# A change to a kernel

A Trainium2 kernel in raw Bass. Each change is traced through the code before it is run; then its result is given, and at the end why.

## The inputs

From the reference program:

~~~python
kernel_name = 'mk_decoder_postln_d1_seqx_r4_29a81e'
~~~

The reference program's inputs, by name, type and shape:

~~~text
x: float32 [2, 512, 1024]
pos_BxS: int32 [2, 512]
ctx_1024: float32 [2, 1024, 256]
L0_attn_Wq: float32 [1024, 1024]
L0_attn_bq: float32 [1024]
L0_attn_Wk: float32 [1024, 1024]
L0_attn_bk: float32 [1024]
L0_attn_Wv: float32 [1024, 1024]
L0_attn_bv: float32 [1024]
L0_attn_Wo: float32 [1024, 1024]
L0_attn_bo: float32 [1024]
L0_xattn_attn_read_w: float32 [256, 3, 4]
L0_xattn_attn_read_g: float32 [768]
L0_xattn_attn_read_b: float32 [768]
L0_xattn_qkv_w: float32 [3, 256, 256]
L0_xattn_attn_wod_w: float32 [264, 256]
L0_xattn_attn_wab_w: float32 [112, 256]
L0_xattn_attn_wab_b: float32 [112]
L0_xattn_attn_du_w: float32 [256, 8]
L0_xattn_attn_du_b: float32 [256]
L0_xattn_mlp_read_w: float32 [256, 2, 4]
L0_xattn_mlp_read_g: float32 [512]
L0_xattn_mlp_read_b: float32 [512]
L0_xattn_mlp_wod_w: float32 [264, 1024]
L0_xattn_mlp_wab_w: float32 [112, 1024]
L0_xattn_mlp_wab_b: float32 [112]
L0_xattn_mlp_du_w: float32 [256, 8]
L0_xattn_mlp_du_b: float32 [256]
L0_ffn_w_gate: int32 [2752, 1024]
L0_ffn_s_gate: float32 [2752]
L0_ffn_w_up: int32 [2752, 1024]
L0_ffn_s_up: float32 [2752]
L0_ffn_w_down: int32 [1024, 2752]
L0_ffn_s_down: float32 [1024]
~~~

## The kernel

This version passes the check below. Parts that the changes do not touch are left out, as marked.

~~~python
from contextlib import ExitStack
import numpy as np
import concourse.bass as bass
from concourse import mybir
F32 = mybir.dt.float32
F32R = mybir.dt.float32r
BF16 = mybir.dt.bfloat16
I32 = mybir.dt.int32
ALU = mybir.AluOpType
ACT = mybir.ActivationFunctionType
AX_X = mybir.AxisListType.X
P = 128
TOK = 1024
SEQ = 512
D = 1024
KC = D // P
NT = TOK // P
# ... lines 18 to 22 left out
SELF_GROUPS = D // P
# ... lines 24 to 36 left out
RING = 2
FAR = 3.0e38
class Chain:
    def __init__(self, eng, sem, per_turn):
        self.eng, self.sem, self.per_turn, self.start, self.n = eng, sem, per_turn, 0, 0
    def turn(self, i):
        self.start, self.n = i * self.per_turn, 0
    def __call__(self, ins):
        self.n += 1
        ins.then_inc(self.sem, 1)
        self.eng.wait_ge(self.sem, self.start + self.n)
    def full(self):
        assert self.n == self.per_turn, f"{self.n} instructions in a turn, {self.per_turn} said"
# ... lines 50 to 67 left out
def attention_buffers(sb, ps, sem, tag):
# ... lines 69 to 71 left out
    A.shift = sb(f"{tag}_shift", [P, RING, H4], F32)
# ... lines 73 to 160 left out
def exponentials(act, A, g, s, heads):
    n = (s % QB + 1) * P
    for j in heads:
        act.wait_ge(A.shift_ready, g * H4 * UNITS + H4 * s + j + 1)
        act.activation(A.probs[:, s % RING, j, 0:n], A.S[:, j, 0:n], ACT.Exp,
                       bias=A.shift[:, s % RING, j:j + 1], scale=-1.0,
                       accum_out=A.sums[:, s % RING, j:j + 1]).then_inc(A.exp_done, 1)
def extrema(dve, A, C, s, heads, scale):
    n = (s % QB + 1) * P
    stand(dve, A.waits_met)
    for j in heads:
        dve.tensor_tensor_reduce(A.S[:, j, 0:n], A.S[:, j, 0:n], C.causal[:, SEQ - n:SEQ], -scale, FAR,
                                 ALU.add, ALU.min,
                                 accum_out=A.shift[:, s % RING, j:j + 1]).then_inc(A.shift_ready, 1)
PAIRS = ((0, 1), (2, 3))
def fused_tensor(pe, A, Q, before, C, g, ended=False, alone_from=UNITS, beside=nothing, inputs_ready=nothing,
                 values_ready=nothing):
# ... lines 178 to 213 left out
def fused_vector(dve, A, C, g, r, scale, out_hi, out_lo, out_free, ended=False, alone_from=UNITS,
                 beside=nothing):
# ... lines 216 to 255 left out
def fused_norm(pool, A, g, u):
    n = (u % QB + 1) * P
    for pair in range(2):
        pool.wait_ge(A.inverse_ready, g * 2 * UNITS + 2 * u + pair + 1)
        for j in PAIRS[pair]:
            p = A.probs[:, u % RING, j, 0:n]
            last = pool.tensor_tensor(p, p, A.inverse[:, u % RING, j:j + 1].broadcast_to((P, n)), ALU.mult)
        last.then_inc(A.probs_ready, 1)
def cross_tensor(pe, A, Q, before, C, g, ended=False):
# ... lines 265 to 298 left out
def cross_vector(dve, A, C, g, out, ended=False):
    for s in range(PV_LAG if ended else UNITS):
# ... lines 301 to 308 left out
        if at := behind(g, s, PV_LAG):
# ... lines 310 to 312 left out
            dve.tensor_tensor(out[:, go, u * P:(u + 1) * P], A.ON[u % RING][:, 0, :], A.inverse_t[:, u % RING, :],
                              ALU.mult).then_inc(A.normed, 1)
def cross_spread(pool, A, C, g, u):
    pool.wait_ge(A.exp_done, g * H4 * UNITS + H4 * u + H4)
    pool.tensor_tensor(A.inverse[:, u % RING, :], A.sums[:, u % RING, :], C.minus_one[:, :],
                       ALU.pow).then_inc(A.inverse_ready, 1)
# ... lines 319 to 321 left out
    pool.tensor_tensor(A.spread[:, u % RING, :, :], each, C.one[:, :, :], ALU.mult).then_inc(A.spread_ready, 1)
def constants(nc, sb, sem):
    C = Constants()
    C.ident = sb("ident", [P, P], F32)
    C.causal = sb("causal", [P, SEQ], F32)
    C.half = sb("minus_half", [P, 4], F32)
    C.eps = sb("eps", [P, 4], F32)
    C.one = sb("ones_of_heads", [P, H4, 32], F32)
    C.minus_one = sb("minus_one_of_heads", [P, H4], F32)
    made = sem("constants_made")
    with nc.Block() as block:
        @block.gpsimd
        def _(pool):
# ... lines 335 to 337 left out
            pool.memset(C.eps[:, :], EPS).then_inc(made, 1)
# ... lines 339 to 350 left out
def rope_buffers(sb):
# ... lines 352 to 354 left out
    R.pos_i, R.pos = sb("pos_i", [P, NT], I32), sb("pos", [P, NT], F32)
    R.angle, R.turns = sb("angle", [P, NT, R.nf], F32), sb("turns", [P, NT, R.nf], F32)
    return R
def rope_angles(dve, R, loaded, order, reduced):
# ... lines 359 to 363 left out
    chain = Chain(dve, order, 0)
    dve.wait_ge(loaded, 16)
    chain(dve.tensor_copy(R.pos[:, :], R.pos_i[:, :]))
    for f in range(R.nf):
        chain(dve.tensor_scalar(ang[:, :, f], R.pos[:, :], float(inv[f]), None, ALU.mult))
    for table, quarter in ((R.cos, 0.25), (R.sin, 0.0)):
        chain(dve.tensor_scalar(k[:, :, :], ang[:, :, :], float(1 / (2 * np.pi)), quarter, ALU.mult, ALU.add))
        chain(dve.tensor_scalar(k[:, :, :], k[:, :, :], magic, None, ALU.add))
        chain(dve.tensor_scalar(k[:, :, :], k[:, :, :], magic, None, ALU.subtract))
        src = ang
        for part in turn_parts:
            chain(dve.scalar_tensor_tensor(table[:, :, :], k[:, :, :], -part, src[:, :, :], ALU.mult, ALU.add))
            src = table
        chain(dve.tensor_scalar(table[:, :, :], table[:, :, :], float(2 * np.pi) * quarter, None, ALU.add))
        chain(dve.tensor_scalar(table[:, :, :], table[:, :, :], 3.1415925, -3.1415925, ALU.min, ALU.max))
# ... lines 379 to 386 left out
    for half in range(2):
# ... lines 388 to 398 left out
class NextRead:
    RAW = 5
    def __init__(self, sb, keep_sem):
        self.raw = sb("raw_weights", [P, self.RAW, D + 4], F32)
# ... lines 403 to 405 left out
    def raw_of(self, c):
        return self.raw[:, c % self.RAW, 0:D]
    def tile(self, c):
        return self.raw[:, c, 0:D]
# ... lines 410 to 427 left out
class WriteInputs:
    def __init__(self, sb):
# ... lines 430 to 434 left out
        self.ctx_w = sb("ctx_w", [P, 2, 2, D], F32)
        self.norm_w = sb("gamma_beta2", [P, 2, 2, 2], F32)
        self.x1 = [sb(f"x1_pair{p}", [P, 2, D], F32) for p in range(NT // 2)]
def self_attention(nc, mem, sem, C, X, scratch, rope, kept):
    scale = (D // 32) ** -0.5
    with ExitStack() as ctx:
        sb, ps = mem(ctx)
# ... lines 442 to 446 left out
        bias = sb("bias", [P, 3], F32)
# ... lines 448 to 472 left out
        LAST = SELF_GROUPS - 1
# ... lines 474 to 476 left out
        def has_next(g, more):
            return not isinstance(g, int) or g + more <= LAST
# ... lines 479 to 481 left out
        with nc.Block() as block:
            @block.sync
            def _(sp):
                for x in (*stored_hi, *stored_lo):
                    sp.sem_inc(x, 16)
                sp.dma_start(wraw[:, OF_PRODUCT[0], 0:D + 1], X["wqkv"][0, OF_PRODUCT[0]]
# ... lines 488 to 490 left out
                for m in OF_PRODUCT[1:]:
                    sp.dma_start(wraw[:, m, 0:D + 1], X["wqkv"][0, m]).then_inc(w_loaded[m], 16)
                sp.dma_start(rope.pos_i[:, :], X["pos"]).then_inc(pos_loaded, 16)
                def load_w(p):
                    for n, m in enumerate(OF_PRODUCT):
                        sp.wait_ge(w_split, 3 * (p - 1) + n + 1)
                        stand(sp, sp_waits_met)
                        sp.dma_start(wraw[:, m, 0:D + 1], X["wqkv"][p, m]).then_inc(w_loaded[m], 16)
# ... lines 499 to 533 left out
            def _(pool):
                def lower(n, p):
                    m = OF_PRODUCT[n]
                    raw = wraw[:, m, 0:D].rearrange("p (c n) -> p c n", c=KC)
# ... lines 538 to 606 left out
            def _(act):
                def upper(n, p):
# ... lines 609 to 612 left out
                    act.copy(bias[:, m:m + 1], wraw[:, m, D:D + 1])
                    act.copy(wh[:, m], wraw[:, m, 0:D].rearrange("p (c n) -> p c n", c=KC)).then_inc(w_hi, 1)
                def beside(p, r, step):
# ... lines 616 to 618 left out
                    if kind == "product" and piece == pieces - 1:
# ... lines 620 to 626 left out
                        act.activation(to, bank[:, :], ACT.Identity, bias=bias[:, m:m + 1]).then_inc(proj_out, 1)
# ... lines 628 to 692 left out
def rstd_of(pool, C, out, var, n, order, done):
    order(pool.tensor_tensor(out, var, C.eps[:, 0:n], ALU.add))
    pool.tensor_tensor(out, out, C.half[:, 0:n], ALU.pow).then_inc(done, 1)
# ... lines 696 to 704 left out
def cross_read(nc, mem, sem, C, X, scratch, cos, sin, kept, H):
    with ExitStack() as ctx:
        sb, ps = mem(ctx)
        RAW, NEAR = kept.RAW, H.NEAR
        woh, wol = sb("woh", [P, KC, D], F32R), sb("wol", [P, KC, D], F32R)
# ... lines 710 to 712 left out
        bo = sb("bo", [P, D], F32)
# ... lines 714 to 717 left out
        x_t = [kept.x, sb("x_t1", [P, D], F32)[:, :]]
# ... lines 719 to 729 left out
        stats, mv = two("stats", [P, 2, 6], F32), two("mv", [P, 2], F32)
        stats3, mv3 = two("stats3", [P, 3, 6], F32), two("mv3", [P, 2, 3], F32)
        rstd, rstd3 = two("rstd", [P, 1], F32), two("rstd3", [P, 3], F32)
        Wo, T = ps("Wo", [P, D], F32), ps("T2", [P, KC, P], F32)
        R, QKV = ps("R", [P, 2, SEQ], F32), ps("QKV", [P, 2, SEQ], F32)
        spare = Wo[:, :].rearrange("p (c t) -> p c t", c=KC)
# ... lines 736 to 741 left out
        names = ("wo_done", "xb_ready", "stats_ready", "rstd_ready", "x1_ready", "x1_turned", "x1_lifted",
# ... lines 743 to 750 left out
        pool_order, pool_order3, waits_met = sem("r_pool_order"), sem("r_pool_order3"), sem("r_dve_waits_met")
        with nc.Block() as block:
# ... lines 753 to 795 left out
            def _(pe):
# ... lines 797 to 810 left out
                def step(s, r, active):
# ... lines 812 to 817 left out
                    if active(1) and not active(0):
                        turn_x1(s, r, spare)
# ... lines 820 to 864 left out
            def _(act):
# ... lines 866 to 871 left out
                def step(s, r, active):
                    if active(1) and not active(0):
                        act.wait_ge(E["x1_turned"], s - 1 + 1)
                        act.copy(xt_t[(r - 1) % 2], spare).then_inc(E["x1_lifted"], 1)
                    if active(3):
# ... lines 877 to 880 left out
                        act.activation(q_signed[:, :, :], T[:, 0:4, :], ACT.Identity, scale=sign[:, 0:1])
# ... lines 882 to 886 left out
                    if active(2):
# ... lines 888 to 890 left out
                        for c in range(6):
                            last = act.activation(ynt[r % 2][:, c, :], T[:, c, :], ACT.Identity,
                                                  scale=gamma_beta[:, 0, c:c + 1], bias=gamma_beta[:, 1, c:c + 1])
# ... lines 894 to 899 left out
            def _(dve):
                dve.sem_inc(qk_lo_ready, 2)
                chain = Chain(dve, sign_order, 0)
                chain(dve.tensor_reduce(parity[:, :], C.ident[:, :].rearrange("p (k two) -> p two k", two=2),
                                        AX_X, ALU.add))
                chain(dve.tensor_scalar(parity[:, :], parity[:, :], 0.25, None, ALU.mult))
# ... lines 906 to 910 left out
                def step(s, r, active):
                    if active(3):
# ... lines 913 to 916 left out
                        dve.tensor_tensor(rot[:, :, :, :].rearrange("p h s f -> p (h s) f"),
                                          QKV[:, 0, :].rearrange("p (h f) -> p h f", f=8),
                                          cs.broadcast_to((P, 64, 8)), ALU.mult)
                        dve.tensor_tensor(rot_cross[:, :, 0, :], qk[:, :, 1, :],
                                          sn.broadcast_to((P, 32, 8)), ALU.mult)
                        dve.tensor_tensor(rot_cross[:, :, 1, :], qk[:, :, 0, :],
                                          sn.broadcast_to((P, 32, 8)), ALU.mult).then_inc(crossed, 1)
                        dve.wait_ge(crossed, t + 1)
                        for half, op in ((0, ALU.subtract), (1, ALU.add)):
# ... lines 926 to 936 left out
                        dve.scalar_tensor_tensor(far["q"][j][:, :, :], T[:, NEAR:4, :], parity[:, 1:2],
                                                 q_signed[:, NEAR:4, :].bitcast(F32), ALU.mult, ALU.add)
                        dve.scalar_tensor_tensor(H.q[:, :, at], T[:, 0:NEAR, :], parity[:, 1:2],
                                                 q_signed[:, 0:NEAR, :].bitcast(F32), ALU.mult, ALU.add
                                                 ).then_inc(qk_lo_ready, 1)
                    if active(0):
# ... lines 943 to 945 left out
                        dve.tensor_tensor(x_t[j], Wo[:, :], x_t[j], ALU.add).then_inc(E["resid_done"], 1)
                        dve.wait_ge(E["resid_done"], s + 1)
                        dve.bn_stats(stats[j][:, 0, :], x_t[j][:, 0:SEQ])
                        dve.bn_stats(stats[j][:, 1, :], x_t[j][:, SEQ:D]).then_inc(gathered, 1)
                        dve.wait_ge(gathered, s + 1)
                        stand(dve, waits_met)
                        dve.bn_aggr(mv[j][:, :], stats[j][:, :, :]).then_inc(E["stats_ready"], 1)
# ... lines 953 to 963 left out
                    if active(0):
                        j = r % 2
                        dve.wait_ge(E["rstd_ready"], s + 1)
# ... lines 967 to 969 left out
                        dve.tensor_scalar(x1[j], x_t[j], mv[j][:, 0:1], rstd[j][:, 0:1],
                                          ALU.subtract, ALU.mult).then_inc(E["x1_ready"], 1)
                    if active(1):
                        t, j = s - 1, (r - 1) % 2
                        dve.wait_ge(E["rstd3_ready"], t + 1)
                        for o in range(3):
                            ins = dve.tensor_scalar(
                                yn[j][:, o * HID:(o + 1) * HID].rearrange("p (a c h) -> p a c h", a=2, c=4),
                                R4[:, :, :, o, :], mv3[j][:, 0, o:o + 1], rstd3[j][:, o:o + 1],
                                ALU.subtract, ALU.mult)
# ... lines 980 to 982 left out
            def _(pool):
                pool.memset(H.v[:, :, :, :], 0.0).then_inc(padded, 1)
                pool.wait_ge(weights_loaded, 64)
                order = Chain(pool, pool_order, 1)
                order3 = Chain(pool, pool_order3, 1)
                def step(s, r, active):
                    if active(0):
                        j = r % 2
                        order.turn(s)
                        pool.wait_ge(x_loaded[j], 8 * (s - j) + 16)
                        pool.tensor_tensor(x_t[j], x_t[j], bo[:, :], ALU.add).then_inc(E["xb_ready"], 1)
                        pool.wait_ge(E["stats_ready"], s + 1)
                        rstd_of(pool, C, rstd[j][:, :], mv[j][:, 1:2], 1, order, E["rstd_ready"])
# ... lines 996 to 1003 left out
        sb, ps = mem(ctx)
# ... lines 1005 to 1054 left out
def cross_write(nc, mem, sem, C, scratch, x2, inputs):
    PAIRS = NT // 2
    PT = 2 * P
    JOBS = ((0, 0), (0, 1), (0, 2), (0, 3), (1, 0), (1, 1), (1, 2), (1, 3))
# ... lines 1059 to 1062 left out
    SERIES = [2.0 / n for n in range(13, 2, -2)]
    with ExitStack() as ctx:
        sb, ps = mem(ctx)
# ... lines 1066 to 1083 left out
        stats, mv = sb("stats_w", [P, 2, 2, 6], F32), sb("mv_w", [P, PAIRS, 2, 2], F32)
        rstd, shift = sb("rstd_w", [P, PAIRS, 2], F32), sb("shift_w", [P, PAIRS, 2], F32)
# ... lines 1086 to 1091 left out
        GU = [ps(f"GU{r}", [P, 2, PT], F32) for r in range(2)]
        gain_added = [sem(f"gain_added{p}") for p in range(PAIRS - 1)]
        residual_added = [sem(f"residual_added{p}") for p in range(PAIRS)]
        names = ("ones_made", "w_done", "low_t_ready", "a_ready", "low_turned", "low_ready", "delta_done", "logs_ready",
                 "o_used", "d_used", "weighed", "prod_ready", "em_ready", "h_ready", "h_turned", "h_lifted", "read_done",
                 "stats2_ready", "rstd2_ready", "yn_ready", "yn_turned", "yn_lifted",
                 "gu_done", "gu_lifted", "gated", "stats_ready", "rstd_ready", "x2_ready", "x2_stored")
        E = {n: sem(f"w_{n}") for n in names}
        dve_order, pool_order, act_order = sem("w_dve_order"), sem("w_pool_order"), sem("w_act_order")
# ... lines 1101 to 1107 left out
        def gate_bank(p, m):
            if p == PAIRS - 1 and m % 4 >= 2:
                return T[:, m % 2, :].rearrange("p (g t) -> p g t", g=2)
            return GU[m % 2][:, :, :]
# ... lines 1112 to 1117 left out
        with nc.Block() as block:
# ... lines 1119 to 1126 left out
            def _(pe):
# ... lines 1128 to 1156 left out
                def read(p):
                    pe.wait_ge(E["h_ready"], p + 1)
# ... lines 1159 to 1224 left out
            def _(act):
                order = Chain(act, act_order, 4 * len(JOBS))
                def front(k, p=None):
# ... lines 1228 to 1232 left out
                    order(act.activation(a_log[:, :, :], W[:, :, A_AT:A_AT + NA], ACT.Abs))
# ... lines 1234 to 1240 left out
                    order(act.activation(d_log[:, :, :], DL[:, :, :], ACT.Abs))
                    order(act.activation(d_log[:, :, :], d_log[:, :, :], ACT.Exp, scale=-1.0))
                    order(act.activation(d_log[:, :, :], d_log[:, :, :], ACT.Ln, bias=1.0))
# ... lines 1244 to 1256 left out
                def norm(p):
                    for j in range(2):
                        act.wait_ge(E["rstd2_ready"], 2 * p + j + 1)
                        r = R[j].rearrange("p (c o h) -> p c o h", c=8, o=2)
                        for o in range(2):
                            ins = act.activation(
                                yn[:, j, o * HID:(o + 1) * HID].rearrange("p (c h) -> p c h", c=8), r[:, :, o, :],
                                ACT.Identity, scale=rstd2[:, p, j, o:o + 1], bias=shift2[:, p, j, o:o + 1])
                        ins.then_inc(E["yn_ready"], 1)
                def lift_yn(p):
                    act.wait_ge(E["yn_turned"], 2 * (p + 1))
                    for c in range(4):
                        gamma, beta = norm_w[:, c // 2, c % 2, 0:1], norm_w[:, c // 2, c % 2, 1:2]
                        act.activation(ynt[:, c, :].rearrange("p (j t) -> p j t", j=2),
                                             T[:, :, c * P:(c + 1) * P], ACT.Identity, scale=gamma, bias=beta
# ... lines 1272 to 1284 left out
                def final(p):
                    act.wait_ge(E["rstd_ready"], p + 1)
                    for j in range(2):
                        act.activation(h[p][:, j, :], x1[p][:, j, :], ACT.Identity, scale=rstd[:, p, j:j + 1],
                                       bias=shift[:, p, j:j + 1]).then_inc(E["x2_ready"], 1)
# ... lines 1290 to 1324 left out
                order.full()
            @block.vector
            def _(dve):
                chain = Chain(dve, dve_order, len(JOBS) * (len(SERIES) + 15) + PAIRS * 3 - 3)
                def logs(k):
                    dve.wait_ge(E["a_ready"], 2 * (k + 1))
                    e = a_log[:, :, :]
                    chain(dve.tensor_scalar(r1[:, :, :], e, 2.0, None, ALU.add))
                    chain(dve.reciprocal(r1[:, :, :], r1[:, :, :]))
                    chain(dve.tensor_tensor(r1[:, :, :], r1[:, :, :], e, ALU.mult))
                    chain(dve.tensor_tensor(r2[:, :, :], r1[:, :, :], r1[:, :, :], ALU.mult))
                    chain(dve.tensor_scalar(log_sum[:, :, :], r2[:, :, :], SERIES[0], None, ALU.mult))
                    for c in SERIES[1:]:
                        chain(dve.scalar_tensor_tensor(log_sum[:, :, :], log_sum[:, :, :], c, r2[:, :, :],
                                                       ALU.add, ALU.mult))
                    chain(dve.scalar_tensor_tensor(log_sum[:, :, :], log_sum[:, :, :], 2.0, r1[:, :, :],
                                                   ALU.add, ALU.mult))
                    chain(dve.scalar_tensor_tensor(e, W[:, :, A_AT:A_AT + NA], 0.0, log_sum[:, :, :],
                                                   ALU.max, ALU.add))
                def coefficients(k):
                    e = a_log[:, :, :]
                    chain(dve.tensor_scalar(r1[:, :, :], e, EPS, None, ALU.add))
                    chain(dve.reciprocal(r1[:, :, :], r1[:, :, :]))
                    chain(dve.tensor_tensor(coef[:, :, :, 0:3],
                                            W[:, :, B_AT:B_AT + NA].rearrange("p j (r c) -> p j r c", c=3),
                                            r1[:, :, :].rearrange("p j (r c) -> p j r c", c=3), ALU.mult))
                def out_gain(k):
                    if k >= 2 and JOBS[k - 2][0] == 1:
                        dve.wait_ge(gain_added[JOBS[k - 2][1]], 16)
                    for j in range(2):
                        dve.tensor_tensor(
# ... lines 1356 to 1358 left out
                            ALU.mult).then_inc(E["o_used"], 1)
                def softplus(k):
                    dve.wait_ge(E["logs_ready"], k + 1)
                    chain(dve.scalar_tensor_tensor(flat(less)[:, :, 3], DL[:, :, :].rearrange("p j f -> p (j f)"), 0.0,
                                                   d_log[:, :, :].rearrange("p j f -> p (j f)"), ALU.max, ALU.add))
                    dve.sem_inc(E["d_used"], 1)
                def exponents(k):
                    for j in range(2):
                        dve.tensor_tensor(
# ... lines 1368 to 1370 left out
                            ALU.mult).then_inc(E["prod_ready"], 1)
                def less_kept(k):
# ... lines 1373 to 1376 left out
                    chain(dve.tensor_tensor(flat(gain)[:, :, 0:3], flat(gain)[:, :, 0:3], features(res)[:, :, 0:3],
                                            ALU.subtract))
                def less_one(k):
                    for j in range(2):
                        dve.wait_ge(E["em_ready"], 2 * k + j + 1)
                        chain(dve.scalar_tensor_tensor(less[:, j, :, 0:3], prod[:, j, :, :], 1.0, less[:, j, :, 0:3],
                                                       ALU.add, ALU.mult))
                def weigh(k):
# ... lines 1385 to 1388 left out
                    chain(dve.tensor_tensor(rows_of(gain), rows_of(gain), rows_of(less), ALU.mult))
                    if w == 1:
                        dve.sem_inc(E["weighed"], 1)
                def add_kept(k):
# ... lines 1393 to 1395 left out
                    if w == 0:
                        chain(dve.tensor_tensor(h[p][:, :, :].rearrange("p j d -> p (j d)"), x, rows_of(gain), ALU.add))
                        dve.sem_inc(E["h_ready"], 1)
                    else:
                        chain(dve.tensor_tensor(x, x, rows_of(gain), ALU.add))
                def read_stats(p):
                    for j in range(2):
# ... lines 1403 to 1406 left out
                        chain(ins)
# ... lines 1408 to 1411 left out
                def gates(p, half):
                    dve.wait_ge(E["gu_lifted"], MC * p + 4 * (half + 1))
                    m = slice(4 * half, 4 * (half + 1))
                    dve.tensor_tensor(mt[p % 2][:, m, :], mt[p % 2][:, m, :], silu[:, m, :], ALU.mult
                                      ).then_inc(E["gated"], 1)
                def final_stats(p):
# ... lines 1418 to 1422 left out
                    chain(ins)
                    stand(dve, waits_met)
                    for j in range(2):
                        ins = dve.bn_aggr(mv[:, p, j, :], stats[:, j, :, :])
                    ins.then_inc(E["stats_ready"], 1)
# ... lines 1428 to 1512 left out
                chain.full()
            @block.gpsimd
            def _(pool):
                order = Chain(pool, pool_order, 1 + 3 * NT + 3 * PAIRS)
                order(pool.memset(minus[:, :], -1.0))
                pool.memset(ones[:, :], 1.0).then_inc(E["ones_made"], 1)
                pool.memset(low[:, :], 1.0).then_inc(E["ones_made"], 1)
                def scale_and_shift(rs, sh, mean, var, n, done):
                    order(pool.tensor_tensor(sh, mean, minus[:, 0:n], ALU.mult))
                    order(pool.tensor_tensor(rs, var, C.eps[:, 0:n], ALU.add))
                    order(pool.tensor_tensor(rs, rs, C.half[:, 0:n], ALU.pow))
                    pool.tensor_tensor(sh, sh, rs, ALU.mult).then_inc(done, 1)
                def read_rstd(p):
                    for j in range(2):
                        pool.wait_ge(E["stats2_ready"], 2 * p + j + 1)
                        scale_and_shift(rstd2[:, p, j, :], shift2[:, p, j, :], mv2[:, p, j, 0, :], mv2[:, p, j, 1, :], 2,
                                        E["rstd2_ready"])
                def final_rstd(p):
                    pool.wait_ge(E["stats_ready"], p + 1)
                    scale_and_shift(rstd[:, p, :], shift[:, p, :], mv[:, p, :, 0], mv[:, p, :, 1], 2, E["rstd_ready"])
                def residual(p):
                    pool.wait_ge(E["h_ready"], p + 1)
                    pool.dma_start(x1[p][:, :, :], h[p][:, :, :], accum_op=ALU.add).then_inc(residual_added[p], 16)
                def add_gain(p):
                    pool.wait_ge(E["weighed"], p + 1)
                    pool.dma_start(x1[p][:, :, :].rearrange("p j d -> p (j d)"), rows_of(gains[job_of(1, p) % 2]),
                                   accum_op=ALU.add).then_inc(gain_added[p], 16)
                residual(0)
                read_rstd(0)
                residual(1)
                residual(2)
                read_rstd(1)
                residual(3)
                read_rstd(2)
                add_gain(0)
                read_rstd(3)
                final_rstd(0)
                add_gain(1)
                final_rstd(1)
                add_gain(2)
                final_rstd(2)
                final_rstd(3)
                order.full()
def feed_forward(nc, mem, sem, C, X, scratch, acc, out):
    with ExitStack() as ctx:
        sb, ps = mem(ctx)
        x2h, x2l = sb("x2h", [P, KC, TOK], F32R), sb("x2l", [P, KC, TOK], F32R)
        raw = sb("ffn_raw", [P, 2, 3, D], I32)
        hi = [[sb(f"ffn_hi{s}{m}", [P, D], F32R) for m in range(3)] for s in range(2)]
        lo = [[sb(f"ffn_lo{s}{m}", [P, D], F32R) for m in range(3)] for s in range(2)]
        scales = sb("ffn_scales", [P, 2, 2], F32)
        gate = sb("ffn_gate", [P, 2, SEQ], F32)
# ... lines 1565 to 1570 stand in the diff
        total = sb("ffn_total", [1, 3, 2], F32)
        flag = sb("ffn_flag", [1, 3], I32)
        GU = [ps(f"ffn_GU{t}", [P, 2 * SEQ], F32) for t in range(2)]
        G, U = [t[:, 0:SEQ] for t in GU], [t[:, SEQ:2 * SEQ] for t in GU]
        Y = [ps(f"Y{r}", [P, D], F32) for r in range(2)]
        XT = (Y[0], Y[1], GU[1])
        w_loaded = [[sem(f"ffn_w_loaded{s}{m}") for m in range(3)] for s in range(2)]
        s_loaded = [sem(f"ffn_s_loaded{s}") for s in range(2)]
        w_hi, w_lo = sem("ffn_w_hi"), sem("ffn_w_lo")
        largest_ready, totalled, total_read, flag_ready, total_summed = (
            sem(f"ffn_{n}") for n in ("largest_ready", "totalled", "total_read", "flag_ready", "total_summed"))
        ones_made, waits_met, dve_waits_met = sem("ffn_ones_made"), sem("ffn_pe_waits_met"), sem("ffn_dve_waits_met")
        gu_done, gate_ready, h_ready, h_hi, h_lo = (sem(f"ffn_{n}") for n in
                                                    ("gu_done", "gate_ready", "h_ready", "h_hi", "h_lo"))
        down_done, added = sem("ffn_down_done"), sem("ffn_added")
        x2_turned, x2_hi, x2_lo = sem("x2_turned"), sem("x2_hi"), sem("x2_lo")
        TURNS = NC // 2
        total_bank = (G[0], Y[0], Y[1])
        LAST = TURNS - 1
        LAST_ORDER = (0, 2, 1, 3)
        SCALED = (0, 1, 2, 3, 4, 5, 6, 7)
        s_down = raw[:, 0, 0, :].bitcast(F32)
        scaled = {t: raw[:, s, m, :].bitcast(F32) for t, (s, m) in zip(range(NT // 2, NT), WEIGHTS[1:])}
# ... lines 1594 to 1599 stand in the diff
            def _(sp):
                def load_w(i, s, m):
                    sp.dma_start(raw[:, s, m, :], X["ffn"][m][2 * i + s]).then_inc(w_loaded[s][m], 16)
                def load_s(i, s):
                    sp.dma_start(scales[:, s, :], X["ffn_s"][2 * i + s]).then_inc(s_loaded[s], 16)
                for s, m in WEIGHTS:
                    load_w(0, s, m)
                for s in range(2):
                    load_s(0, s)
                with sp.Fori(0, TURNS - 1) as i:
                    for n, (s, m) in enumerate(WEIGHTS):
                        sp.wait_ge(w_lo, 6 * i + n + 1)
                        load_w(i + 1, s, m)
                    for s in range(2):
                        sp.wait_ge(h_ready, 4 * i + 2 * s + 2)
                        load_s(i + 1, s)
                sp.wait_ge(w_lo, 6 * LAST + 1)
                sp.dma_start(s_down, X["s_down"]).then_inc(s_down_loaded, 16)
                for t in range(NT):
                    sp.wait_ge(o_ready, t + 1)
                    sp.dma_start(out[t], acc[:, t, :]).then_inc(stored, 16)
                sp.wait_ge(stored, 16 * NT)
# ... lines 1622 to 1642 stand in the diff
            def _(pe):
                def total_of(i, part):
                    pe.wait_ge(largest_ready, 3 * i + part + 1)
                    pe.matmul(total_bank[part][0:1, 0:2], ones[:, :], largest[:, part, :], start=True,
                              stop=True).then_inc(totalled, 1)
                def whether_lower(i, part):
                    pe.wait_ge(flag_ready, 3 * i + part + 1)
                    stand(pe, waits_met)
                    return pe.value_load(flag[0:1, part:part + 1], min_val=0, max_val=1)
                def gate_up(i, s, th, lower):
                    at = slice(th * SEQ, (th + 1) * SEQ)
                    pairs = ((hi, x2h), (hi, x2l), (lo, x2h)) if lower else ((hi, x2h), (hi, x2l))
                    for m, bank in ((0, G[th]), (1, U[th])):
                        terms = [(w, x, c) for c in range(KC) for w, x in pairs]
                        for n, (w, x, c) in enumerate(terms):
                            last = pe.matmul(bank, w[s][m][:, c * P:(c + 1) * P], x[:, c, at],
                                             start=(n == 0), stop=(n == len(terms) - 1))
                    last.then_inc(gu_done, 1)
                def down(i, t, lower, in_turn=True):
                    th = t // 4
                    if in_turn and t % 4 == 0:
                        pe.wait_ge(h_lo, 4 * i + 3 + th)
                    if t >= 2:
                        pe.wait_ge(added, NT * i + t)
                    pairs = ((hh, hi), (hl, hi), (hh, lo)) if lower else ((hh, hi), (hl, hi))
                    for half in range(2):
                        at = slice(half * SEQ, (half + 1) * SEQ)
                        terms = [(h, w, s) for s in range(2) for h, w in pairs]
                        for n, (h, w, s) in enumerate(terms):
                            last = pe.matmul(Y[t % 2][:, at], h[:, s, t * P:(t + 1) * P], w[s][2][:, at],
                                             start=(n == 0), stop=(n == len(terms) - 1))
                    last.then_inc(down_done, 1)
                def gate_up_half(i, s, th, lower):
                    if s:
                        pe.wait_ge(h_ready, 4 * i + 2 * s + th - 1)
                    gate_up(i, s, th, lower)
                def chosen(present, products):
                    with pe.If(present):
# ... lines 1681 to 1683 left out
                def turn_x2(t):
                    if t >= 3:
                        pe.wait_ge(x2_lo, t - 2)
                    for c in range(KC):
                        last = pe.transpose(XT[t % 3][:, c * P:(c + 1) * P], acc[:, t, c * P:(c + 1) * P], C.ident[:, :])
                    last.then_inc(x2_turned, 1)
                def turn(i):
# ... lines 1691 to 1707 left out
                    pe.wait_ge(h_ready, 4 * (i + 1))
                    total_of(i + 1, 0)
                    chosen(present, lambda lower: [down(i, t, lower) for t in range(4, NT)])
                def last_turn(i):
                    present = [None] * 3
                    for s in range(2):
# ... lines 1714 to 1717 left out
                        else:
                            pe.wait_ge(h_ready, 4 * i + 1)
# ... lines 1720 to 1730 left out
                    pe.wait_ge(h_ready, 4 * i + 3)
                    chosen(present[1], lambda lower: gate_up(i, 1, 1, lower))
                    present[2] = whether_lower(i, 2)
                    pe.wait_ge(h_lo, 4 * i + 4)
                    chosen(present[2], lambda lower: [down(i, t, lower, False) for t in range(4, NT)])
                for t in range(NT):
                    turn_x2(t)
                    if t == 4:
                        pe.wait_ge(ones_made, 1)
                        total_of(0, 0)
                turn(0)
                with pe.Fori(1, LAST) as i:
                    turn(i)
                last_turn(LAST)
            @block.scalar
            def _(act):
                def upper(i, n):
                    s, m = WEIGHTS[n]
                    act.wait_ge(w_loaded[s][m], 16 * (i + 1))
                    act.copy(hi[s][m][:, :], raw[:, s, m, :]).then_inc(w_hi, 1)
                def gated(i, pos, n):
                    s, th = n // 2, n % 2
                    act.wait_ge(s_loaded[s], 16 * (i + 1))
                    act.wait_ge(gu_done, 4 * i + pos + 1)
                    act.activation(gate[:, pos % 2, :], G[th], ACT.Silu,
                                   scale=scales[:, s, 0:1]).then_inc(gate_ready, 1)
                    act.wait_ge(h_ready, 4 * i + pos + 1)
                    act.copy(hh[:, s, th * SEQ:(th + 1) * SEQ], hf[:, pos % 2, :]).then_inc(h_hi, 1)
                def turn(i):
                    for n in (2, 3):
                        upper(i, n)
                    for n in range(4):
                        gated(i, n, n)
                        if n == 0:
                            for k in (4, 5):
                                upper(i, k)
                        if n == 2:
                            for k in (0, 1):
                                upper(i + 1, k)
                def normalise(t):
# ... lines 1771 to 1776 stand in the diff
                    act.copy(x2h[:, :, t * P:(t + 1) * P], XT[t % 3][:, :].rearrange("p (c n) -> p c n", c=KC)
                             ).then_inc(x2_hi, 1)
                    if t in (2, 3):
                        upper(0, t - 2)
                with act.Fori(0, LAST) as i:
                    turn(i)
                for n in (2, 3):
                    upper(LAST, n)
                for pos, n in enumerate(LAST_ORDER):
                    gated(LAST, pos, n)
# ... lines 1787 to 1793 stand in the diff
                def split(i, n):
                    dve.wait_ge(w_hi, 6 * i + n + 1)
                    s, m = WEIGHTS[n]
                    dve.tensor_tensor(lo[s][m][:, :], raw[:, s, m, :], hi[s][m][:, :].bitcast(F32),
                                      ALU.subtract).then_inc(w_lo, 1)
                    dve.wait_ge(w_lo, 6 * i + n + 1)
                    ins = dve.tensor_reduce(largest[:, n // 2, n % 2:n % 2 + 1], lo[s][m][:, :].bitcast(F32),
                                            AX_X, ALU.max, apply_absolute_value=True)
                    if n % 2:
                        ins.then_inc(largest_ready, 1)
                def read_total(i, part):
                    dve.wait_ge(totalled, 3 * i + part + 1)
                    dve.tensor_copy(total[:, part, :], total_bank[part][0:1, 0:2]).then_inc(total_read, 1)
                    dve.wait_ge(total_read, 3 * i + part + 1)
                    dve.tensor_scalar(total[:, part, 0:1], total[:, part, 0:1], total[:, part, 1:2], None,
                                      ALU.add).then_inc(total_summed, 1)
                    dve.wait_ge(total_summed, 3 * i + part + 1)
                    dve.tensor_scalar(flag[:, part:part + 1], total[:, part, 0:1], 0.0, None,
                                      ALU.is_gt).then_inc(flag_ready, 1)
                def gated(i, pos, n):
                    s, th = n // 2, n % 2
                    dve.wait_ge(s_loaded[s], 16 * (i + 1))
                    dve.wait_ge(gate_ready, 4 * i + pos + 1)
                    dve.scalar_tensor_tensor(hf[:, pos % 2, :], U[th], scales[:, s, 1:2], gate[:, pos % 2, :],
                                             ALU.mult, ALU.mult).then_inc(h_ready, 1)
                def gated_lower(i, pos, n):
                    s, th = n // 2, n % 2
                    at = slice(th * SEQ, (th + 1) * SEQ)
                    dve.wait_ge(h_hi, 4 * i + pos + 1)
                    dve.tensor_tensor(hl[:, s, at], hf[:, pos % 2, :], hh[:, s, at].bitcast(F32),
                                      ALU.subtract).then_inc(h_lo, 1)
                def add(i, t):
                    dve.wait_ge(down_done, NT * i + t + 1)
                    if isinstance(i, int):
                        dve.tensor_copy(acc[:, t, :], Y[t % 2][:, :]).then_inc(added, 1)
                    else:
                        dve.tensor_tensor(acc[:, t, :], acc[:, t, :], Y[t % 2][:, :], ALU.add).then_inc(added, 1)
                def turn(i):
                    for n in (2, 3):
                        split(i, n)
                    for n in range(4):
                        gated(i, n, n)
                        if n in (0, 2):
                            read_total(i, 1 + n // 2)
                        gated_lower(i, n, n)
                        if n == 0:
                            for k in (4, 5):
                                split(i, k)
                        if n == 2:
                            for k in (0, 1):
                                split(i + 1, k)
                    for t in range(NT):
# ... lines 1846 to 1852 stand in the diff
                def finish_sum(t):
                    dve.wait_ge(down_done, NT * LAST + t + 1)
                    dve.tensor_tensor(acc[:, t, :], acc[:, t, :], Y[t % 2][:, :], ALU.add).then_inc(added, 1)
                    dve.wait_ge(added, NT * LAST + t + 2)
                    scale(t)
                def finish_scaled(t):
                    dve.wait_ge(down_done, NT * LAST + t + 1)
                    dve.tensor_tensor(scaled[t], Y[t % 2][:, :], s_down, ALU.mult).then_inc(added, 1)
                    dve.wait_ge(added, NT * LAST + t + 2)
                    dve.wait_ge(x2_added[t], 16)
                    chain(dve.tensor_tensor(acc[:, t, :], acc[:, t, :], scaled[t], ALU.add))
                def statistics(t):
                    dve.wait_ge(x2_added[t], 16)
                    dve.bn_stats(stats[:, t, 0, :], acc[:, t, 0:SEQ])
                    chain(dve.bn_stats(stats[:, t, 1, :], acc[:, t, SEQ:D]))
                    stand(dve, dve_waits_met)
                    dve.bn_aggr(mv[:, t, :], stats[:, t, :, :]).then_inc(stats_ready, 1)
                def last_turn(i):
                    for n in (2, 3):
                        split(i, n)
                    for pos, n in enumerate(LAST_ORDER[:2]):
                        gated(i, pos, n)
                        read_total(i, 1 + pos)
                        gated_lower(i, pos, n)
                        if pos == 0:
                            for k in (4, 5):
                                split(i, k)
                    gated(i, 2, LAST_ORDER[2])
                    gated_lower(i, 2, LAST_ORDER[2])
                    for t in range(4):
                        finish_sum(t)
                    for t in range(4, NT):
                        scale(t)
# ... lines 1886 to 1894 stand in the diff
                for t in range(NT):
                    dve.wait_ge(x2_hi, t + 1)
                    at = slice(t * P, (t + 1) * P)
                    dve.tensor_tensor(x2l[:, :, at], XT[t % 3][:, :].rearrange("p (c n) -> p c n", c=KC),
                                      x2h[:, :, at].bitcast(F32), ALU.subtract).then_inc(x2_lo, 1)
                    if t in (2, 3):
                        split(0, t - 2)
                    if t == 3:
                        read_total(0, 0)
                dve.sem_inc(added, 1)
                turn(0)
                with dve.Fori(1, LAST) as i:
                    turn(i)
                last_turn(LAST)
WEIGHTS = ((0, 0), (0, 1), (1, 0), (1, 1), (0, 2), (1, 2))
def decoder_layer(nc, X, out):
    scratch = {
        n: nc.dram_tensor(f"scratch_{n}", shape, F32, kind="Internal").ap() for n, shape in (
            ("o_hi", (SELF_GROUPS, P, TOK)), ("o_lo", (SELF_GROUPS, P, TOK)), ("x1", (NT, P, D)),
            ("q", (X_GROUPS - ReadHeads.NEAR, P, TOK)), ("k", (2, X_GROUPS - ReadHeads.NEAR, P, TOK)),
            ("x2", (NT, P, D)))}
    with ExitStack() as outer:
        def mem(ctx, side="left"):
            return (lambda name, shape, dt: ctx.enter_context(nc.sbuf_tensor(name, shape, dt, side=side)),
                    lambda name, shape, dt: ctx.enter_context(nc.psum_tensor(name, shape, dt)))
        taken = []
        def sem(name):
            taken.append(nc.alloc_semaphore(name=name))
            return taken[-1]
        def phase(program, *args):
            program(nc, mem, sem, *args)
            nc.clear_and_free_semaphores(taken)
            nc.all_engine_barrier()
            taken.clear()
        sb, _ = mem(outer)
        C = constants(nc, sb, sem)
        rope = rope_buffers(sb)
        heads_kept = ExitStack()
# ... lines 1933 to 1941 left out
        with ExitStack() as sums:
            acc = mem(sums)[0]("x2_then_sums", [P, NT, D], F32)
            with write_kept:
                phase(cross_write, C, scratch, acc, inputs)
            phase(feed_forward, C, X, scratch, acc, out)
def lay_out(inputs):
# ... lines 1948 to 1953 left out
    x = a["x"].reshape(TOK, D)
    f["x"] = x.reshape(NT, P, D)
    f["xT"] = chunks(x.T)
    qkv = []
    for n in "qkv":
        w = a[f"L0_attn_W{n}"].T.reshape(KC, P, SELF_GROUPS, P).transpose(2, 1, 0, 3).reshape(SELF_GROUPS, P, D)
# ... lines 1960 to 1983 left out
    f["ctx"] = a["ctx_1024"].transpose(2, 0, 1).reshape(2, P, 2, D).transpose(1, 0, 2, 3)
    f["pos"] = a["pos_BxS"].reshape(NT, P).T
    padded = NC * P
    for n, name in ((0, "gate"), (1, "up")):
        w = np.pad(a[f"L0_ffn_w_{name}"], [(0, padded - INTER), (0, 0)])
        f[f"ffn{n}"] = w.T.reshape(KC, P, NC, P).transpose(2, 1, 0, 3).reshape(NC, P, D)
    f["ffn2"] = np.pad(a["L0_ffn_w_down"].T, [(0, padded - INTER), (0, 0)]).reshape(NC, P, D)
# ... lines 1991 to 1994 left out
def kernel(**inputs):
# ... lines 1996 to 2004 left out
    out = nc.dram_tensor("out", (NT, P, D), F32, kind="ExternalOutput").ap()
    decoder_layer(nc, X, out)
    r = run_bass_kernel_spmd(nc, [{f"in_{k}": v for k, v in arrays.items()}], core_ids=[0])
    return r.results[0]["out"].reshape(2, SEQ, D)
~~~

## The check

Each version is built for the chip and then run in the instruction-level simulator with its race detector on. The run must end, and the outputs must be finite and agree with the reference within bounds. A version can fail by a data race, a semaphore race, a deadlock, NaN or inf, wrong values, a read of memory that it has not written, or a refusal by the build. The simulator fills memory that was never written with NaN and refuses most reads of bytes that still belong to an earlier tile.

## Change 1, to the kernel above

~~~diff
--- before.py
+++ after.py
@@ -1565,6 +1565,7 @@
         hf = sb("ffn_h", [P, 2, SEQ], F32)
         hh, hl = sb("ffn_hh", [P, 2, TOK], F32R), sb("ffn_hl", [P, 2, TOK], F32R)
         ones, minus = sb("ffn_ones", [P, 1], F32), sb("ffn_minus_one", [P, 1], F32)
+        per_column, minus_per_column = sb("ffn_per_column", [P, 1], F32), sb("ffn_minus_per_column", [P, 1], F32)
         stats, mv = sb("stats_f", [P, NT, 2, 6], F32), sb("mv_f", [P, NT, 2], F32)
         rstd, shift = sb("rstd_f", [P, NT], F32), sb("shift_f", [P, NT], F32)
         largest = sb("ffn_largest", [P, 3, 2], F32)
@@ -1594,6 +1595,9 @@
         s_down_loaded, x2_added = sem("s_down_loaded"), [sem(f"x2_added{t}") for t in range(NT)]
         acc_scaled, stats_ready, rstd_ready, o_ready, stored = (
             sem(f"f_{n}") for n in ("acc_scaled", "stats_ready", "rstd_ready", "o_ready", "stored"))
+        sum_ready, mean_ready, squares_ready = (sem(f"f_{n}") for n in ("sum_ready", "mean_ready", "squares_ready"))
+        ON_SCALAR = NT // 2
+        spare = GU[0]
         dve_order, pool_order = sem("f_dve_order"), sem("f_pool_order")
         with nc.Block() as block:
             @block.sync
@@ -1622,21 +1626,40 @@
             @block.gpsimd
             def _(pool):
                 pool.memset(ones[:, :], 1.0).then_inc(ones_made, 1)
-                order = Chain(pool, pool_order, 1 + 3 * NT)
+                order = Chain(pool, pool_order, 3 + 3 * NT)
                 order(pool.memset(minus[:, :], -1.0))
+                order(pool.memset(per_column[:, :], 1.0 / D))
+                order(pool.memset(minus_per_column[:, :], -1.0 / D))
                 def add_x2(t, n):
                     pool.wait_ge(acc_scaled, n)
                     pool.dma_start(acc[:, t, :], scratch["x2"][t], accum_op=ALU.add).then_inc(x2_added[t], 16)
                 def scale_and_shift(t):
-                    pool.wait_ge(stats_ready, t + 1)
+                    pool.wait_ge(stats_ready, t - ON_SCALAR + 1)
                     order(pool.tensor_tensor(shift[:, t:t + 1], mv[:, t, 0:1], minus[:, :], ALU.mult))
                     order(pool.tensor_tensor(rstd[:, t:t + 1], mv[:, t, 1:2], C.eps[:, 0:1], ALU.add))
                     order(pool.tensor_tensor(rstd[:, t:t + 1], rstd[:, t:t + 1], C.half[:, 0:1], ALU.pow))
                     pool.tensor_tensor(shift[:, t:t + 1], shift[:, t:t + 1], rstd[:, t:t + 1], ALU.mult
                                        ).then_inc(rstd_ready, 1)
+                def minus_mean(t):
+                    pool.wait_ge(sum_ready, t + 1)
+                    pool.tensor_tensor(shift[:, t:t + 1], mv[:, t, 0:1], minus_per_column[:, :], ALU.mult
+                                       ).then_inc(mean_ready, 1)
+                def scale_and_shift_of_squares(t):
+                    pool.wait_ge(squares_ready, t + 1)
+                    order(pool.tensor_tensor(rstd[:, t:t + 1], mv[:, t, 1:2], per_column[:, :], ALU.mult))
+                    order(pool.tensor_tensor(rstd[:, t:t + 1], rstd[:, t:t + 1], C.eps[:, 0:1], ALU.add))
+                    order(pool.tensor_tensor(rstd[:, t:t + 1], rstd[:, t:t + 1], C.half[:, 0:1], ALU.pow))
+                    pool.tensor_tensor(shift[:, t:t + 1], shift[:, t:t + 1], rstd[:, t:t + 1], ALU.mult
+                                       ).then_inc(rstd_ready, 1)
                 for n, t in enumerate(SCALED):
                     add_x2(t, n + 1)
-                for t in range(NT):
+                    if t == 5:
+                        minus_mean(0)
+                for t in range(ON_SCALAR):
+                    if t + 1 < ON_SCALAR:
+                        minus_mean(t + 1)
+                    scale_and_shift_of_squares(t)
+                for t in range(ON_SCALAR, NT):
                     scale_and_shift(t)
                 order.full()
             @block.tensor
@@ -1771,6 +1794,15 @@
                     act.wait_ge(rstd_ready, t + 1)
                     act.activation(acc[:, t, :], acc[:, t, :], ACT.Identity, scale=rstd[:, t:t + 1],
                                    bias=shift[:, t:t + 1]).then_inc(o_ready, 1)
+                def sum_of(t):
+                    act.wait_ge(x2_added[t], 16)
+                    act.activation(spare[:, :], acc[:, t, :], ACT.Identity, accum_out=mv[:, t, 0:1]
+                                   ).then_inc(sum_ready, 1)
+                def squares_of(t):
+                    act.wait_ge(mean_ready, t + 1)
+                    act.wait_ge(sum_ready, t + 1)
+                    act.activation(spare[:, :], acc[:, t, :], ACT.Square, bias=shift[:, t:t + 1],
+                                   accum_out=mv[:, t, 1:2]).then_inc(squares_ready, 1)
                 act.preload_act_table_set("silu_and_others")
                 for t in range(NT):
                     act.wait_ge(x2_turned, t + 1)
@@ -1787,7 +1819,21 @@
                     if pos == 0:
                         for k in (4, 5):
                             upper(LAST, k)
-                for t in range(NT):
+                    if pos == 2:
+                        act.wait_ge(h_ready, 4 * LAST + 2)
+                        sum_of(0)
+                        squares_of(0)
+                sum_of(1)
+                for t in range(ON_SCALAR):
+                    if t:
+                        act.wait_ge(squares_ready, t)
+                        squares_of(t)
+                    if 1 <= t < ON_SCALAR - 1:
+                        act.wait_ge(squares_ready, t + 1)
+                        sum_of(t + 1)
+                    if t:
+                        normalise(t - 1)
+                for t in range(ON_SCALAR - 1, NT):
                     normalise(t)
             @block.vector
             def _(dve):
@@ -1846,7 +1892,7 @@
                         add(i, t)
                         if t == 4:
                             read_total(i + 1, 0)
-                chain = Chain(dve, dve_order, NT + NT // 2)
+                chain = Chain(dve, dve_order, NT)
                 def scale(t):
                     dve.wait_ge(s_down_loaded, 16)
                     dve.tensor_tensor(acc[:, t, :], acc[:, t, :], s_down, ALU.mult).then_inc(acc_scaled, 1)
@@ -1886,9 +1932,7 @@
                         if t == 5:
                             gated(i, 3, LAST_ORDER[3])
                             gated_lower(i, 3, LAST_ORDER[3])
-                    for t in range(4):
-                        statistics(t)
-                    for t in range(4, NT):
+                    for t in range(ON_SCALAR, NT):
                         finish_scaled(t)
                         statistics(t)
                     chain.full()
~~~

### Trace

1. Hunks in order.
- SBUF: `per_column` and `minus_per_column`, [128,1] F32 each.
- Semaphores `sum_ready`, `mean_ready`, `squares_ready`; `ON_SCALAR` = 4; `spare` = `GU[0]`, PSUM [128,1024] F32, two banks.
- Pool: two chained memsets, chain total 3+24 = 27; `scale_and_shift` waits for `t - 4 + 1`; new `minus_mean` and `scale_and_shift_of_squares`; `minus_mean(0)` sits after `add_x2(5, 6)`.
- Scalar: `sum_of` and `squares_of`, writing `spare` and `mv[:, t, 0:1]` / `mv[:, t, 1:2]`; pair 0 runs at `pos == 2`, the rest interleave with `normalise`.
- Vector: chain total 12 becomes 8; `statistics` for tiles 0 to 3 is dropped.

2. New constants. Both memsets go through `order`, which waits on `pool_order` after each, so the values 1/1024 and -1/1024 have landed before any pool reader. SBUF grows by two one-column tensors; the growth is small.

3. Chain totals. Pool: 3 memsets, 4 tiles × 3 in `scale_and_shift_of_squares`, 4 × 3 in `scale_and_shift` = 27; `minus_mean` is not chained. 27 matches. Vector: `finish_scaled` has one and `statistics` one (the second `bn_stats`), for 4 tiles = 8 = `NT`. Both `full()` asserts hold.

4. Is `GU[0]` free when Scalar first writes it? `LAST_ORDER` = (0,2,1,3), with th = n % 2: positions 0 and 1 use th 0, positions 2 and 3 use th 1. `G[0]` and `U[0]` are last read at position 1: `G[0]` by Scalar's Silu, `U[0]` by Vector, whose increment takes `h_ready` to 4·LAST+2. Scalar waits for 4·LAST+3 in `gated` at position 2 and again for 4·LAST+2. PE's writes for position 1 precede that through `gu_done`. `total_bank[0]` is `G[0]`, but total 0 of LAST is read in the turn before; parts 1 and 2 use `Y[0]` and `Y[1]`. `XT` does not contain `GU[0]`. PE at position 3 writes `GU[1]`, other banks. Some PE lines of `last_turn` are left out; the printed banks give none of its products `GU[0]` after position 1. The PSUM rule of the Trainium skill against two engines in one bank and quadrant is met.

5. Are the operands legal? Scalar writes F32 to PSUM, a 4-byte dtype, which the Trainium skill's PSUM page allows; the accumulator goes to SBUF as in `exponentials`. Pool touches only SBUF (`mv`, `shift`, `rstd`). Square reads a [128,1] SBUF bias. Nothing is refused here.

6. Does waiting inside position 2 deadlock? Scalar holds at `sum_of(0)` on `x2_added[0]`, then at `squares_of(0)` on `mean_ready` 1. Vector after position 2 runs `gated_lower(i, 2, ...)`; its `h_hi` 4·LAST+3 comes from the copy inside Scalar's `gated` before `sum_of(0)`. Then `finish_sum(0..3)` brings `acc_scaled` to 4, `scale(4)` to 5, `scale(5)` to 6, and only then `if t == 5` reaches `gated(i, 3, ...)`, needing Scalar's position 3. Pool's adds 0 to 5 need `acc_scaled` up to 6, all given by then, and `minus_mean(0)` follows. So `mean_ready` 1 arrives, `squares_of(0)` issues, and position 3 goes on.

7. Could PE need position 3 before `down_done` for tiles 0 to 3? Scalar's position 3 yields only `gate_ready` and `h_hi`, which only Vector waits for in the printed lines, and Vector takes them after `finish_sum(3)` in both versions. PE's position 3 product waits for `h_ready` 4·LAST+3, already given. Closed. `add_x2(6, 7)` stands behind `minus_mean(0)`, and `scale(6)` behind position 3; neither is needed earlier.

8. Mean and variance of tile 0. `sum_of(0)` reads `acc` after `x2_added[0]` = 16 and writes the sum. Pool, at `sum_ready` 1, writes shift = -sum/1024. `squares_of(0)` computes (x - mean)², sum into `mv[:, 0, 1:2]`. Pool multiplies by 1/1024, adds eps, raises to C.half, and shift becomes -mean·rstd. `normalise` gives x·rstd + shift. The formula is the population variance of D = 1024 values, as the bn path gives. Pool's late read of `shift` is ordered behind `minus_mean` by `mean_ready` → Square → `squares_ready`. Pool overwrites `shift` only after Square, which read it as bias, has completed.

9. Does `sum_of(1)` overwrite `spare` while `squares_of(0)` is still writing? No `squares_ready` wait stands in front of it. Between them is `gated` at position 3: its Silu increments `gate_ready`, Vector takes that and raises `h_ready` to 4·LAST+4, and Scalar waits for it. The Trainium skill calls ScalarE's queue strict FIFO, but issue order alone would not close this. Does the later Silu's increment cover the earlier Square? The ScalarE page has the stages pipelined, and this kernel already lets one increment cover an earlier instruction (`act.copy(bias...)` before `act.copy(wh...)`). The detector accepts that form; the write-write pair is covered.

10. Scalar's tail against pool, by hand.
- `sum_of(1)`: `sum_ready` 2. Pool t=0: `minus_mean(1)`, then tile 0 at `squares_ready` 1, `rstd_ready` 1.
- Scalar t=1: `squares_ready` 1, `squares_of(1)`, wait 2, `sum_of(2)` makes `sum_ready` 3, `normalise(0)`. Pool t=1: `minus_mean(2)`, tile 1.
- Scalar t=2: `squares_of(2)` on `mean_ready` 3, wait 3, `sum_of(3)`, `normalise(1)` on `rstd_ready` 2, given by pool t=1. Pool t=2: `minus_mean(3)` on `sum_ready` 4, tile 2.
- Scalar t=3: wait 3, `squares_of(3)`, `normalise(2)`. Pool t=3 does tile 3. Then `normalise(3)` to `normalise(7)`.
No cycle, and every reuse of `spare` has a wait in between.

11. Semaphore owners: `sum_ready` and `squares_ready` Scalar alone, `mean_ready` pool alone, `stats_ready` Vector alone. Vector gives `stats_ready` 1 to 4 for tiles 4 to 7; pool waits for 1 to 4. `rstd_ready` counts 1 to 8 in tile order.

12. Removed `statistics(0..3)`: its waits on `x2_added[0..3]` move to Scalar, and Vector touches those tiles no more. `finish_scaled(4)` now starts sooner and writes `raw[:, 0, 1, :]`. Its readers are Scalar's upper, waited for by `w_hi`, and Vector's split, whose `w_lo` it waited for. The other slots (1,0), (1,1), (0,2) had their splits by position 0. `scaled` does not cover slot (0,0), which holds `s_down`. `normalise` overwrites `acc` in place only after `rstd_ready`, hence after both Scalar reads.

13. Weighing: no fault is established. The riskiest access is the Scalar write of `spare` in `sum_of(1)`, closed by the `h_ready` 4·LAST+4 wait in `gated`; the next is the hold at position 2, closed by `scale(5)` preceding position 3. The remaining doubt is in left-out PE lines and whether the detector takes the covered increment. The forecast is that the version passes.

Verdict before the run: it passes the check (chance of passing: 85 in 100).

### Result

The version passed the check.

## Why change 1 passed

A near version deadlocked:

~~~text
DeadlockException: Deadlock detected!
simulate(): machine quiescent with 10 timeline(s) still parked — deadlock:
  Core 0: DVE waits for ACT, ACT waits for PL, PL waits for DVE.
  The program has branches, so an instruction said to be still to come may never run.
  Core 0: DVE is stuck at I-15427 (TensorScalarPtr, kernel.py:1862): ffn_gate_ready (Sem124) is 43 and must be >= 44. ACT I-15065 (Activation, kernel.py:1777) would add 1, but comes 3 instructions after I-15061, where ACT is stuck.
[cut]
~~~

From that version to this one:

~~~diff
--- before.py
+++ after.py
@@ -1654,5 +1654,6 @@
                 for n, t in enumerate(SCALED):
                     add_x2(t, n + 1)
-                minus_mean(0)
+                    if t == 5:
+                        minus_mean(0)
                 for t in range(ON_SCALAR):
                     if t + 1 < ON_SCALAR:
~~~

The place most likely to break is the hold inside Scalar's `pos == 2`: `squares_of(0)` waits for `mean_ready` while position 3 is still to come. Vector reaches position 3 only after `scale(5)`, which brings `acc_scaled` to 6. Pool's adds for t = 0 to 5 need at most 6, and `if t == 5: minus_mean(0)` stands right behind them, so `mean_ready` 1 arrives without position 3.

In the near version `minus_mean(0)` followed the whole loop, so Pool first met `add_x2(6, 7)`. That waits for `acc_scaled` 7, given by `scale(6)`, which comes after `gated(i, 3, LAST_ORDER[3])`. Vector is stuck there: `ffn_gate_ready` is 43 and must reach 44, that is 4·LAST+4 with LAST = 10. The adding Scalar activation comes 3 instructions after the one where ACT is stuck. The message's "DVE waits for ACT, ACT waits for PL, PL waits for DVE" is that cycle. Its printed part does not name ACT's or Pool's semaphore; from the moved line they are likely `mean_ready` and `acc_scaled`.

The rule comes from the code: each engine issues its program in order, so no wait may stand ahead of the increment it depends on through the other engines. The reuse of `GU[0]` is also ordered, by the `h_ready` waits in Scalar's `gated` and, between the other passes, by the `sum_ready` and `squares_ready` waits.

The trace in hindsight. Step 6 decided it: `acc_scaled` reaches 6 before Vector's position 3, and `minus_mean(0)` needs no more. Step 7 adds that `add_x2(6, 7)` stands behind it, which is exactly what the near version reversed. Steps 4 and 7 rested partly on left-out PE lines. Step 9's "The detector accepts that form" was a guess from similar code; the pass settles it for this checker, as it does the doubt about the left-out PE lines, but settles neither for the chip.

To carry over. When a change makes one engine wait in mid-sequence for a result from an in-order queue, list every wait ahead of that result's instruction on the queue, and check that each count is reached before the other engines need the stalled one.
